# A change to a kernel

A Trainium2 kernel in raw Bass. Each change is traced through the code before it is run; then its result is given, and at the end why.

## The inputs

From the reference program:

~~~python
kernel_name = 'mk_gnn_preln_d2_gnn_r32_451b53'
~~~

The reference program's inputs, by name, type and shape:

~~~text
x: float32 [3125, 32]
src: int32 [100000]
dst: int32 [100000]
edge_attr_4: float32 [100000, 4]
L0_gnn_W1: float32 [64, 64]
L0_gnn_b1: float32 [64]
L0_gnn_W2: float32 [64, 128]
L0_gnn_b2: float32 [128]
L0_gnn_W3: float32 [128, 64]
L0_gnn_b3: float32 [64]
L0_gnn_W4: float32 [64, 32]
L0_gnn_b4: float32 [32]
~~~

## The kernel

This version passes the check below. Parts that the changes do not touch are left out, as marked.

~~~python
import numpy as np
import concourse.bass as bass
from concourse import mybir
from contextlib import ExitStack
F32 = mybir.dt.float32
BF16 = mybir.dt.bfloat16
F16 = mybir.dt.float16
I32 = mybir.dt.int32
I16 = mybir.dt.int16
ALU = mybir.AluOpType
ACT = mybir.ActivationFunctionType
AX = mybir.AxisListType
NODES, EDGES, FEAT, HID, HID2 = 3125, 100000, 32, 64, 128
P = 128
BLOCKS = -(-NODES // P)
LASTN = NODES - (BLOCKS - 1) * P
HI = BLOCKS
TILES = 4
BATCH = TILES * P
BATCHES = -(-EDGES // BATCH)
TAIL = EDGES - (BATCHES - 1) * BATCH
GB = BATCHES - P
SPAN = 64
PSPAN = 20
PCOLS = PSPAN * HI
PAD_DST = 4095
CCOLS = -(-(NODES + PSPAN) * HI // 2) * 2
SCOLS = BLOCKS * P
ITERS, ALPHA, BETA = 10, 0.1, 0.9
GAMMA = float(np.float32(BETA ** ITERS + ALPHA * sum(BETA ** i for i in range(ITERS))))
# ... lines 31 to 36 stand in the diff
    with ctx:
        def sb(name, shape, dt):
            return ctx.enter_context(nc.sbuf_tensor(name, shape, dt))
        def sem(name):
            return ctx.enter_context(nc.semaphore(name))
        def dram(name, shape, dt):
            return nc.dram_tensor(name, shape, dt, kind="Internal").ap()
        p_tab = dram("p_tab", (SCOLS, HID), F32)
# ... lines 45 to 50 stand in the diff
        key = sb("key", [P, BATCHES, TILES], F32)
        locol = sb("locol", [P, BATCHES, TILES], F16)
        relcol = sb("relcol", [P, BATCHES, TILES], I16)
        tab = sb("tab", [1, BATCHES * 4], I32)
        ident = sb("ident", [P, P], F32)
        identb = sb("identb", [P, P], BF16)
        iota_c = sb("iota_c", [P, PCOLS], F16)
        iota_l = sb("iota_l", [P, P], F16)
        iota_s = sb("iota_s", [P, SPAN], F32)
        pcol = sb("pcol", [P, 1], F32)
        w2s = sb("w2s", [P, HID2], F32)
        w3s = sb("w3s", [HID2, HID], F32)
        w4s = sb("w4s", [HID + 1, FEAT + 1], F32)
        b2c = sb("b2c", [HID2, 1], F32)
        ones1 = sb("ones1", [1, P], F32)
        b3r = sb("b3r", [1, TILES, HID], F32)
        idx = sb("idx", [P, 2, TILES], I32)
        onesb = sb("onesb", [P, 1], BF16)
        stats = sb("stats", [P, 4, BLOCKS], F32)
        class Region:
            def __init__(self, ap):
                self.ap, self.at = ap, 0
            def take(self, n):
                self.at += n
# ... lines 75 to 81 stand in the diff
        ohT = r.take(2 * BATCH).rearrange("p (s n) -> p s n", s=2)[0:SPAN]
        ohS = r.take(2 * TILES * SPAN).rearrange("p (s j n) -> p s j n", s=2, j=TILES)
        ohL = r.take(TILES * P).bitcast(BF16).rearrange("p (s j n) -> p s j n", s=2, j=TILES)
        ohC = r.take(TILES * PCOLS).bitcast(BF16).rearrange("p (s j n) -> p s j n", s=2, j=TILES)
        h1s = r.take(TILES * HID)
        h1t = r.take(2 * P)
        h2s = r.take(BATCH)
# ... lines 89 to 94 stand in the diff
        osb = [r.take(CHUNK)[0:3 * FEAT] for _ in range(2)]
        r = Region(sT[:, :])
        y3 = [r.take(BLOCKS * 3 * FEAT // 2).bitcast(BF16).rearrange("p (b k f) -> p b k f", k=3, f=FEAT) for _ in range(2)]
        yv = r.take(4 * FEAT).rearrange("p (b f) -> p b f", f=FEAT)
# ... lines 99 to 105 stand in the diff
        hT = carve(SCOLS)[0:FEAT + 1, :]
        pq = carve(SCOLS).rearrange("p (b f) -> p b f", f=2 * HID)
        lnb = carve(SCOLS)
# ... lines 109 to 111 left out
        dN = carve(1024).bitcast(I32).rearrange("p (c e) -> p c e", c=2)
# ... lines 113 to 115 left out
        relF = carve(1024).rearrange("p (c e) -> p c e", c=2)
        keyF = carve(1024).rearrange("p (c e) -> p c e", c=2)
        floF = carve(1024).rearrange("p (c e) -> p c e", c=2)
# ... lines 119 to 124 stand in the diff
        pmn = sb("pmn", [P, 4], F32)
        pmx = sb("pmx", [P, 4], F32)
        bmn = sb("bmn", [P, 2], F32)
# ... lines 128 to 130 left out
        psum = ctx.enter_context(nc.psum_tensor("psum", [P, 8, 512], F32))
        banks = [psum[:, n, :] for n in range(8)]
        H1, H1T, H2, H3, SEG, CP = banks[0], banks[1], banks[2:4], banks[4], banks[5], banks[6:8]
# ... lines 134 to 137 left out
        s_idxN, s_keyN = sem("s_idxN"), sem("s_keyN")
        s_fill, s_evac = sem("s_fill"), sem("s_evac")
# ... lines 140 to 144 left out
        ohT_made, ohS_made = sem("ohT_made"), sem("ohS_made")
        ohC_made = [sem(f"ohC_made{u}") for u in range(2)]
        cp_done = [sem(f"cp_done{u}") for u in range(2)]
        cp_added = [sem(f"cp_added{u}") for u in range(2)]
# ... lines 149 to 172 stand in the diff
        @block.sync
        def _(sp):
            xv = x[0:(BLOCKS - 1) * P, :].rearrange("(b p) f -> p b f", p=P)
            sp.dma_start(x_sb[:, 0:BLOCKS - 1, :], xv).then_inc(s_x, 16)
# ... lines 177 to 186 left out
            sp.dma_start(p_tab.rearrange("(b p) f -> p b f", p=P), pq[:, :, 0:HID]).then_inc(s_tables, 16)
            sp.dma_start(q_tab.rearrange("(b p) f -> p b f", p=P), pq[:, :, HID:2 * HID]).then_inc(s_tables, 16)
            sp.wait_ge(s_keyN, 1)
            sp.dma_start(rel_d[0:P, :], relN[:, 0, :]).then_inc(s_rel, 16)
# ... lines 191 to 196 stand in the diff
            sp.wait_ge(s_rel, 32)
            sp.wait_ge(s_tables, 48)
            def load(i, s, prev, done64):
# ... lines 200 to 203 left out
                if prev is not None:
                    sp.wait_ge(ohT_made, prev)
                sp.dma_start(relb[:, s, :], rel_d[bass.ds(i, 1), :].rearrange("o e -> (o e)").partition_broadcast(SPAN)).then_inc(rel_loaded[s], 16)
# ... lines 207 to 228 stand in the diff
            G.iota(iota_l[:, :], [[1, P]], base=0, channel_multiplier=0, allow_small_or_imprecise_dtypes=True).then_inc(s_const, 1)
            G.iota(iota_s[:, :], [[1, SPAN]], base=0, channel_multiplier=0, allow_small_or_imprecise_dtypes=True).then_inc(s_const, 1)
            G.iota(pcol[:, :], [[1, 1]], base=0, channel_multiplier=1, allow_small_or_imprecise_dtypes=True).then_inc(s_const, 1)
            G.memset(ident[:, :], 0.0).then_inc(s_const, 1)
# ... lines 233 to 240 left out
            def gather(i, s, loads, prev):
                g.wait_ge(idx_loaded[s], loads)
                if prev is not None:
                    g.wait_ge(h1_done, prev)
                g.sem_inc(gathers_begun, 1)
# ... lines 246 to 256 stand in the diff
                                   (wpq[0:FEAT, 0:HID], W1[0:FEAT, :]), (wpq[0:FEAT, HID:2 * HID], W1[FEAT:2 * FEAT, :]),
                                   (w1b[:, :], W1[FEAT:2 * FEAT, :]),
                                   (w2s[0:HID, :], W2), (w2s[HID:2 * HID, :], W2), (w3s[:, :], W3),
# ... lines 260 to 265 left out
            for f, (what, n) in enumerate(FILLS):
                act.wait_ge(s_fill, f + 1)
                bank = banks[f % 8]
                if what == "hT":
                    w = len(groups(n)) * P
                    A.activation(hT[0:FEAT, n * 512:n * 512 + w], bank[0:FEAT, 0:w], ACT.Copy).then_inc(s_evac, 1)
                elif what == "pq":
# ... lines 273 to 279 stand in the diff
            def stage1(i):
                act.wait_ge(h1_done, i + 1)
                if not isinstance(i, int) or i >= 1:
                    act.wait_ge(h1t_done, i)
                A.activation(h1s[:, :], H1[:, 0:TILES * HID], ACT.Relu).then_inc(h1_out, 1)
            def stage2(i):
                act.wait_ge(h1t_done, i + 1)
                if not isinstance(i, int) or i >= 1:
                    act.wait_ge(h2_done, i)
                A.activation(h1t[:, :], H1T[:, 0:2 * P], ACT.Copy).then_inc(h1t_out, 1)
            def stage3(i):
                act.wait_ge(h2_done, i + 1)
                if not isinstance(i, int) or i >= 1:
                    act.wait_ge(h3_done, i)
                A.activation(h2s[:, :].rearrange("p (q e) -> p q e", q=2), psum[:, 2:4, 0:256], ACT.Relu, bias=b2c[:, 0:1]).then_inc(h2_out, 1)
            def stage4(i):
                act.wait_ge(h3_done, i + 1)
# ... lines 297 to 317 stand in the diff
                    lo, hi = SPLIT[f]
                    ins = A.activation(turned_cols(w, lo * P, (hi - lo) * P)[0:k, :], bankb[4 * s + f][0:k, 0:(hi - lo) * P], ACT.Copy)
# ... lines 320 to 341 left out
            with act.Fori(0, (ITERS - 2) // 2) as m:
                for u in range(2):
                    for n in range(CHUNKS):
# ... lines 345 to 350 stand in the diff
            def link(ins):
                chain[0] += 1
                ins.then_inc(s_dve, 1)
                dve.wait_ge(s_dve, chain[0])
            def wide(ap):
                return ap.unsqueeze(2).to_broadcast([P, ap.shape[1], FEAT])
# ... lines 357 to 396 left out
            for c in range(2):
                link(V.tensor_scalar(relF[:, c, :], dN[:, c, :], bmn[:, c:c + 1], None, ALU.subtract))
                for u in range(2):
                    q = slice(u * 256, u * 256 + 256)
# ... lines 401 to 406 stand in the diff
            link(V.tensor_scalar(bmx[:, :], bmx[:, :], float(SPAN), None, ALU.is_ge))
# ... lines 408 to 413 left out
            V.memset(sT[0:HID + 1, :], 0.0).then_inc(s_clear, 1)
            half = T0 // 2 // 2 * 2
            V.memset(C[:, 0:half], 0.0).then_inc(s_clear, 1)
# ... lines 417 to 422 stand in the diff
            def is0(i, n):
                return isinstance(i, int) and i < n
            def onehots(i, s, loads):
                dve.wait_ge(rel_loaded[s], loads)
                if not is0(i, 2):
                    dve.wait_ge(h1_done, i - 1)
                V.tensor_scalar(ohT[:, s, :], relb[:, s, :], pcol[0:SPAN, 0:1], None, ALU.is_equal).then_inc(ohT_made, 1)
                if not is0(i, 2):
                    dve.wait_ge(seg_done, i - 1)
                V.tensor_tensor(ohS[:, s, :, :], iota_s[:, :].unsqueeze(1).to_broadcast([P, TILES, SPAN]),
                                relcol[:, bass.ds(i, 1), :].rearrange("p o j -> p (o j)").unsqueeze(2).to_broadcast([P, TILES, SPAN]),
                                ALU.is_equal).then_inc(ohS_made, 1)
# ... lines 435 to 455 left out
            def add_sums(i):
                b = dve.value_load(tab[0:1, bass.ds(4 * i, 1)], min_val=0, max_val=NODES - 1)
                dve.wait_ge(seg_done, i + 1)
                if not is0(i, 1):
# ... lines 460 to 480 stand in the diff
                    dve.wait_ge(turned, w - 1)
                V.tensor_copy(stage[s][:, 0:k * HI], C[:, bass.ds(w * (P * HI), k * HI)]).then_inc(staged, 1)
            def turn_out(w, s, k):
                dve.wait_ge(turned, w + 1)
                lo = SPLIT[3][0] * P
# ... lines 486 to 492 stand in the diff
            with dve.Fori(0, BLOCKS // 2 - 1) as m:
# ... lines 494 to 528 left out
            def split(y, res, dest):
# ... lines 530 to 532 left out
                return V.tensor_tensor(dest[:, :, 2, :], res, dest[:, :, 1, :], ALU.subtract)
            for k in range(3):
# ... lines 535 to 540 stand in the diff
                k = hi - lo
                rows = P if hi < BLOCKS else LASTN
# ... lines 543 to 549 left out
                def step(ins):
                    done[0] += 1
                    ins.then_inc(y_step, 1)
                    dve.wait_ge(y_step, (5 * q if not last else 5 * CHUNKS * t + n) + done[0])
                step(V.tensor_tensor(yb, rv, c, ALU.mult))
# ... lines 555 to 561 stand in the diff
                step(V.tensor_copy(dest[:, :, 0, :], yb))
                step(V.tensor_tensor(rb, yb, dest[:, :, 0, :], ALU.subtract))
# ... lines 564 to 566 left out
                new_y(0, n, n % 2, 0)
            with dve.Fori(0, (ITERS - 2) // 2) as m:
# ... lines 569 to 576 stand in the diff
            for f, (what, n) in enumerate(FILLS):
                bank = banks[f % 8]
# ... lines 579 to 584 left out
                elif what == "pq":
                    pe.wait_ge(s_evac, 7)
                    pe.wait_ge(s_wpq, 1)
                    pe.wait_ge(s_h3one, 7)
# ... lines 589 to 595 stand in the diff
                last.then_inc(s_fill, 1)
            pe.wait_ge(s_evac, PRE)
            def later(i, n):
                return not (isinstance(i, int) and i < n)
# ... lines 600 to 610 left out
            def stage2(i):
                pe.wait_ge(h1_out, i + 1)
                if later(i, 1):
                    pe.wait_ge(h1t_out, i)
                for c in range(2):
                    last = T.transpose(H1T[:, c * P:(c + 1) * P], h1s[:, c * P:(c + 1) * P], ident[:, :])
                last.then_inc(h1t_done, 1)
            def stage3(i):
                pe.wait_ge(h1t_out, i + 1)
                if later(i, 1):
                    pe.wait_ge(h2_out, i)
                for q in range(2):
# ... lines 623 to 638 stand in the diff
                if later(i, 1):
                    pe.wait_ge(seg_added, i)
                for j in range(TILES):
                    last = T.matmul(SEG[0:HID + 1, 0:SPAN], h3s[:, j, :], ohS[:, s, j, :], start=j == 0, stop=j == TILES - 1)
                last.then_inc(seg_done, 1)
            def counts(i, s):
                for u in range(2):
                    pe.wait_ge(ohC_made[u], i + 1)
                    if later(i, 1):
                        pe.wait_ge(cp_added[u], i)
# ... lines 649 to 675 stand in the diff
                    pe.wait_ge(turn_a, w - 1)
                    pe.wait_ge(turn_d, w - 1)
                v = stage[s].rearrange("p (t a) -> p t a", a=HI)
                for f, (lo, hi) in enumerate(SPLIT):
# ... lines 680 to 686 stand in the diff
                for s in range(2):
                    turn(2 * m + s, s, P)
# ... lines 689 to 741 left out
            with pe.Fori(0, (ITERS - 2) // 2) as m:
                iteration(2 * m + 1, 1)
# ... lines 744 to 749 stand in the diff
    from concourse.bass_utils import run_bass_kernel_spmd as run
    nc = bacc.Bacc("TRN2", target_bir_lowering=False, num_devices=1)
# ... lines 752 to 759 left out
~~~

## The check

Each version is built for the chip and then run in the instruction-level simulator with its race detector on. The run must end, and the outputs must be finite and agree with the reference within bounds. A version can fail by a data race, a semaphore race, a deadlock, NaN or inf, wrong values, a read of memory that it has not written, or a refusal by the build. The simulator fills memory that was never written with NaN and refuses most reads of bytes that still belong to an earlier tile. The race detector takes semaphore waits and drains, with what follows from them, as order. Queue order serves between TensorE's matmuls and transposes, except in the row-tile case below; on another engine it does not order a compute instruction's write after an earlier compute instruction's read, whatever the distance. It also counts as data races, when nothing orders them, two engines on one PSUM bank and 32-partition quadrant, reads included; two matmuls from different row tiles of one tiling mode into one bank and quadrant; and two Pool instructions in which different Q7 cores both read or both write the same 16 partitions, the cores being counted from each operand's start partition. A wait on an engine's compute instruction covers its earlier compute instructions. Most reads of SBUF or PSUM bytes last written under another tensor's name are refused, padding included.

## Change 1, to the kernel above

~~~diff
--- before.py
+++ after.py
@@ -31,6 +31,9 @@
 EPS = 1e-5
 CHUNK = 512
 CHUNKS = -(-NODES // CHUNK)
+SCANS = 4
+SCAN = -(-NODES * BLOCKS // ((ITERS - 2) * SCANS) // 2) * 2
+assert SCAN * (ITERS - 2) * SCANS <= CCOLS
 def build(nc, x, src, dst, W1, b1, W2, b2, W3, b3, W4, b4, out):
     V, A, T, G = nc.vector, nc.scalar, nc.tensor, nc.gpsimd
     ctx = ExitStack()
@@ -45,6 +48,10 @@
         q_tab = dram("q_tab", (SCOLS, HID), F32)
         idx_d = dram("idx_d", (P, BATCHES * TILES), I32)
         rel_d = dram("rel_d", (BATCHES, BATCH), I16)
+        dst_d = dram("dst_d", (BATCHES, BATCH), I32)
+        dcol_d = dram("dcol_d", (P, BATCHES * TILES), I32)
+        y_tab = dram("y_tab", (SCOLS, FEAT), F32)
+        max_d = dram("max_d", (P,), F32)
         tab_d = dram("tab_d", (BATCHES, 4), I32)
         C = sb("C", [P, CCOLS], BF16)
         sT = sb("sT", [P, SCOLS], F32)
@@ -75,7 +82,12 @@
                 assert self.at <= self.ap.shape[1], (self.at, self.ap.shape)
                 return self.ap[:, self.at - n:self.at]
         work = sb("work", [P, 6650], F32)
+        flags = sb("flags", [1, 2], I32)
+        mrow = sb("mrow", [1, P + 1], F32)
+        roff = sb("roff", [P, 1], F32)
+        gidx = sb("gidx", [P, 5, TILES], I32)
         r = Region(work[:, :])
+        grow = work[0:SPAN, 2 * TILES * HID:2 * TILES * HID + BATCH].bitcast(I32)
         gat = r.take(2 * TILES * HID).rearrange("p (s n) -> p s n", s=2)
         relb = r.take(BATCH).bitcast(I16).rearrange("p (s n) -> p s n", s=2)[0:SPAN]
         pw = r.take(2 * HID).rearrange("p (s n) -> p s n", s=2)[0:SPAN]
@@ -89,6 +101,13 @@
         h3s = r.take(TILES * (HID + 1)).rearrange("p (j n) -> p j n", j=TILES)
         r = Region(work[:, :])
         stage = [r.take(P * HI // 2).bitcast(BF16) for _ in range(2)]
+        maxima = stage[1][:, 0:SCAN]
+        ycur = stage[0].bitcast(F32)[:, 0:BLOCKS * FEAT].rearrange("p (b f) -> p b f", f=FEAT)
+        ygat = stage[0].bitcast(F32)[:, 800:800 + TILES * FEAT]
+        ylo = stage[0].bitcast(F32)[:, 1000:1000 + TILES * P].rearrange("p (j n) -> p j n", j=TILES)
+        yexp = stage[1].bitcast(F32)[:, 0:HI * FEAT].rearrange("p (a f) -> p a f", f=FEAT)
+        zrow = stage[1].bitcast(F32)[0:1, 1088:1600]
+        yhi = stage[1].bitcast(F32)[:, 800:800 + TILES * HI].rearrange("p (j n) -> p j n", j=TILES)
         x1 = r.take(BLOCKS * FEAT).rearrange("p (b f) -> p b f", f=FEAT)
         hg = r.take(BLOCKS * FEAT).rearrange("p (b f) -> p b f", f=FEAT)
         ah = r.take(BLOCKS * FEAT).rearrange("p (b f) -> p b f", f=FEAT)
@@ -99,7 +118,7 @@
         yr = r.take(4 * FEAT).rearrange("p (b f) -> p b f", f=FEAT)
         sum3 = r.take(FEAT)
         degrow = sT[0:1, :]
-        TAILF = 3 * SCOLS + 8 * 1024 + 512 + 784 + 800 + 192
+        TAILF = 3 * SCOLS + 9 * 1024 + 512 + 2 * 784 + 800 + 192
         T0 = (CCOLS - 2 * TAILF) // 2 * 2
         r = Region(C[:, T0:T0 + 2 * TAILF].bitcast(F32))
         carve = r.take
@@ -119,6 +138,8 @@
         relN = carve(512).bitcast(I16).rearrange("p (c e) -> p c e", c=2)
         srcf = carve(1024).rearrange("p (c e) -> p c e", c=2)
         idxt = carve(BATCHES * TILES).bitcast(I32).rearrange("p (g j) -> p g j", j=TILES)
+        dclF = carve(1024).rearrange("p (c e) -> p c e", c=2)
+        dcolt = carve(BATCHES * TILES).bitcast(I32).rearrange("p (g j) -> p g j", j=TILES)
         x_sb = carve(BLOCKS * FEAT).rearrange("p (b f) -> p b f", f=FEAT)
         wpq = carve(2 * HID)[0:FEAT + 1]
         w1b = carve(HID)[0:FEAT]
@@ -149,24 +170,48 @@
         h1_done, h1_out, h1t_done, h1t_out = sem("h1_done"), sem("h1_out"), sem("h1t_done"), sem("h1t_out")
         h2_done, h2_out, h3_done, h3_out = sem("h2_done"), sem("h2_out"), sem("h3_done"), sem("h3_out")
         seg_done, seg_added = sem("seg_done"), sem("seg_added")
-        s_x1pad, s_x1, s_res, s_out = sem("s_x1pad"), sem("s_x1"), sem("s_res"), sem("s_out")
+        s_gen, flag_set, turns, edges_done = sem("s_gen"), sem("flag_set"), sem("turns"), sem("edges_done")
+        scanned, s_max, s_max2, flag2_set, turns2 = sem("scanned"), sem("s_max"), sem("s_max2"), sem("flag2_set"), sem("turns2")
+        s_x1pad, s_x1, s_res, s_out, s_out2 = sem("s_x1pad"), sem("s_x1"), sem("s_res"), sem("s_out"), sem("s_out2")
         staged, turned, turn_a, turn_d = sem("staged"), sem("turned"), sem("turn_a"), sem("turn_d")
         m_done, ones_set = sem("m_done"), sem("ones_set")
         dg_done, dg_out, dg_col = sem("dg_done"), sem("dg_out"), sem("dg_col")
         v2, sd2, dmx, sdd = sem("v2"), sem("sd2"), sem("dmx"), sem("sdd")
         y_set, o_done, o_out, r_done, y_made = sem("y_set"), sem("o_done"), sem("o_out"), sem("r_done"), sem("y_made")
         y_step, gathers_begun = sem("y_step"), sem("gathers_begun")
+        y2_step = sem("y2_step")
+        NW, NC = -(-NODES // SPAN), -(-NODES // PSPAN)
+        LOADS = 3 * 16 + TILES * 16
+        PSTEP, SSTEP, CSTEP = 16 + 3, 4, 4
+        P_AT = LOADS + 2
+        MLP_AT = P_AT + NW * PSTEP
+        S_AT = MLP_AT + 8
+        K_AT = S_AT + NW * SSTEP
+        C_AT = K_AT + 6
+        TURNS = C_AT + NC * CSTEP
+        GCOL = 13
+        Y_LOADS = 2 * 16 + TILES * 16
+        YT_AT = Y_LOADS + 4
+        YTURNS = YT_AT + 2 * TILES
+        PASS = 16 + 1 + BATCHES * YTURNS + 1
+        def general(e, body_fast, body_general):
+            e.wait_ge(flag_set, 1)
+            wide_batches = e.value_load(flags[0:1, 0:1], min_val=0, max_val=1)
+            with e.If(wide_batches < 1):
+                body_fast()
+            with e.Else():
+                body_general()
         SPLIT = [(0, 6), (6, 12), (12, 18), (18, HI)]
         bankb = [b[:, :].bitcast(BF16) for b in banks]
         MB = 15
         def turned_cols(w, lo, n):
             return C[:, bass.ds(w * NODES + lo, n)]
         FILLS = [("hT", n) for n in range(7)] + [("src", c) for c in range(2)] + [("pq", n) for n in range(7)] + \
-                [(a, c) for a in ("lo", "key", "rel") for c in range(2)]
+                [(a, c) for a in ("lo", "key", "rel", "dcol") for c in range(2)]
         PQ_DONE = FILLS.index(("pq", 6)) + 1
         SRC_DONE = FILLS.index(("src", 1)) + 1
         PRE = len(FILLS)
-        NAT = {"src": srcf, "lo": floF, "key": keyF, "rel": relF}
+        NAT = {"src": srcf, "lo": floF, "key": keyF, "rel": relF, "dcol": dclF}
         def groups(n):
             return range(4 * n, min(4 * n + 4, BLOCKS))
         block = ctx.enter_context(nc.Block())
@@ -191,6 +236,10 @@
             sp.dma_start(rel_d[P:BATCHES, :], relN[0:GB, 1, :]).then_inc(s_rel, 16)
             sp.dma_start(tab_d[0:P, :], tabN[:, 0, :]).then_inc(s_tabw, 16)
             sp.dma_start(tab_d[P:BATCHES, :], tabN[0:GB, 1, :]).then_inc(s_tabw, 16)
+            sp.dma_start(dst_d[0:P, :], dN[:, 0, :]).then_inc(s_gen, 16)
+            sp.dma_start(dst_d[P:BATCHES, :], dN[0:GB, 1, :]).then_inc(s_gen, 16)
+            sp.wait_ge(s_evac, PRE)
+            sp.dma_start(dcol_d, dcolt[:, :, :].rearrange("p g j -> p (g j)")).then_inc(s_gen, 16)
             sp.wait_ge(s_tabw, 32)
             sp.dma_start(tab[:, :], tab_d.rearrange("g c -> (g c)").rearrange("(o n) -> o n", o=1)).then_inc(s_tab, 16)
             sp.wait_ge(s_tab, 16)
@@ -207,22 +256,57 @@
                 if prev is not None:
                     sp.wait_ge(h1_done, prev)
                 sp.dma_start(pw[:, s, :], p_tab[bass.ds(base, SPAN), :]).then_inc(pw_loaded[s], 16)
-            load(0, 0, None, None)
-            load(1, 1, None, None)
-            with sp.Fori(1, BATCHES // 2) as m:
-                for s in range(2):
-                    load(2 * m + s, s, 2 * m + s - 1, 64 * m)
+            def edges():
+                load(0, 0, None, None)
+                load(1, 1, None, None)
+                with sp.Fori(1, BATCHES // 2) as m:
+                    for s in range(2):
+                        load(2 * m + s, s, 2 * m + s - 1, 64 * m)
+            def edges_general():
+                sp.wait_ge(s_gen, 48)
+                with sp.Fori(0, BATCHES) as i:
+                    at = i * TURNS + 1
+                    sp.wait_ge(turns, at)
+                    sp.dma_start(idx[:, 0, :], idx_d[:, bass.ds(TILES * i, TILES)]).then_inc(turns, 16)
+                    sp.wait_ge(turns, at + 16)
+                    sp.dma_start(gidx[:, 1, :], dcol_d[:, bass.ds(TILES * i, TILES)]).then_inc(turns, 16)
+                    sp.wait_ge(turns, at + 32)
+                    sp.dma_start(grow, dst_d[bass.ds(i, 1), :].rearrange("o e -> (o e)").partition_broadcast(SPAN)).then_inc(turns, 16)
+                    with sp.Fori(0, NW) as w:
+                        sp.wait_ge(turns, at + P_AT + w * PSTEP)
+                        sp.dma_start(pw[:, 0, :], p_tab[bass.ds(w * SPAN, SPAN), :]).then_inc(turns, 16)
+            general(sp, edges, edges_general)
             sp.wait_ge(s_x1pad, 1)
             sp.dma_start(x1[:, 0:BLOCKS - 1, :], xv).then_inc(s_x1, 16)
             sp.dma_start(x1[0:LASTN, BLOCKS - 1, :], x[(BLOCKS - 1) * P:NODES, :]).then_inc(s_x1, 16)
+            sp.wait_ge(s_max, 1)
+            sp.dma_start(max_d.rearrange("(n o) -> n o", o=1), roff[:, 0:1]).then_inc(s_max2, 16)
+            sp.wait_ge(s_max2, 16)
+            sp.dma_start(mrow[:, 1:P + 1], max_d.rearrange("(o n) -> o n", o=1)).then_inc(s_max2, 16)
             for n in range(CHUNKS):
                 sp.wait_ge(s_res, n + 1)
                 lo, hi = 4 * n, min(4 * n + 4, BLOCKS)
                 if hi < BLOCKS:
-                    sp.dma_start(out[lo * P:hi * P, :].rearrange("(b p) f -> p b f", p=P), x1[:, lo:hi, :]).then_inc(s_out, 16)
+                    sp.dma_start(out[lo * P:hi * P, :].rearrange("(b p) f -> p b f", p=P), ycur[:, lo:hi, :]).then_inc(s_out, 16)
                 else:
-                    sp.dma_start(out[lo * P:NODES, :], x1[0:LASTN, lo, :]).then_inc(s_out, 16)
+                    sp.dma_start(out[lo * P:NODES, :], ycur[0:LASTN, lo, :]).then_inc(s_out, 16)
             sp.wait_ge(s_out, 16 * CHUNKS)
+            sp.wait_ge(flag2_set, 1)
+            large = sp.value_load(flags[0:1, 1:2], min_val=0, max_val=1)
+            with sp.If(large > 0):
+                with sp.Fori(0, ITERS + 1) as t:
+                    sp.wait_ge(turns2, t * PASS + 1)
+                    sp.dma_start(y_tab.rearrange("(b p) f -> p b f", p=P), ycur).then_inc(turns2, 16)
+                    with sp.Fori(0, BATCHES) as i:
+                        at = t * PASS + 17 + i * YTURNS + 1
+                        sp.wait_ge(turns2, at)
+                        sp.dma_start(gidx[:, 0, :], idx_d[:, bass.ds(TILES * i, TILES)]).then_inc(turns2, 16)
+                        sp.wait_ge(turns2, at + 16)
+                        sp.dma_start(gidx[:, 1, :], dcol_d[:, bass.ds(TILES * i, TILES)]).then_inc(turns2, 16)
+                sp.wait_ge(turns2, (ITERS + 1) * PASS + 1)
+                sp.dma_start(out[0:(BLOCKS - 1) * P, :].rearrange("(b p) f -> p b f", p=P), ycur[:, 0:BLOCKS - 1, :]).then_inc(s_out2, 16)
+                sp.dma_start(out[(BLOCKS - 1) * P:NODES, :], ycur[0:LASTN, BLOCKS - 1, :]).then_inc(s_out2, 16)
+                sp.wait_ge(s_out2, 32)
         @block.gpsimd
         def _(g):
             G.iota(iota_c[:, :], [[1, PCOLS]], base=0, channel_multiplier=0, allow_small_or_imprecise_dtypes=True).then_inc(s_const, 1)
@@ -246,11 +330,30 @@
                 for j in range(TILES):
                     G.indirect_dma_start(out=gat[:, s, j * HID:(j + 1) * HID], out_offset=None, in_=q_tab,
                                          in_offset=bass.IndirectOffsetOnAxis(ap=idx[:, s, j:j + 1], axis=0)).then_inc(landed[s], 16)
-            gather(0, 0, 16, None)
-            gather(1, 1, 16, None)
-            with g.Fori(1, BATCHES // 2) as m:
-                for s in range(2):
-                    gather(2 * m + s, s, 16 * m + 16, 2 * m + s - 1)
+            def edges():
+                gather(0, 0, 16, None)
+                gather(1, 1, 16, None)
+                with g.Fori(1, BATCHES // 2) as m:
+                    for s in range(2):
+                        gather(2 * m + s, s, 16 * m + 16, 2 * m + s - 1)
+            def edges_general():
+                with g.Fori(0, BATCHES) as i:
+                    g.wait_ge(turns, i * TURNS + 1 + 48)
+                    g.sem_inc(gathers_begun, 1)
+                    for j in range(TILES):
+                        G.indirect_dma_start(out=gat[:, 0, j * HID:(j + 1) * HID], out_offset=None, in_=q_tab,
+                                             in_offset=bass.IndirectOffsetOnAxis(ap=idx[:, 0, j:j + 1], axis=0)).then_inc(turns, 16)
+            general(g, edges, edges_general)
+            g.wait_ge(flag2_set, 1)
+            large = g.value_load(flags[0:1, 1:2], min_val=0, max_val=1)
+            with g.If(large > 0):
+                with g.Fori(0, ITERS + 1) as t:
+                    with g.Fori(0, BATCHES) as i:
+                        g.wait_ge(turns2, t * PASS + 17 + i * YTURNS + 1 + 32)
+                        g.sem_inc(gathers_begun, 1)
+                        for j in range(TILES):
+                            G.indirect_dma_start(out=ygat[:, j * FEAT:(j + 1) * FEAT], out_offset=None, in_=y_tab,
+                                                 in_offset=bass.IndirectOffsetOnAxis(ap=gidx[:, 1, j:j + 1], axis=0)).then_inc(turns2, 16)
         @block.scalar
         def _(act):
             for dst_ap, src_ap in ((wpq[FEAT:FEAT + 1, 0:HID], b1.rearrange("(o n) -> o n", o=1)),
@@ -273,7 +376,7 @@
                     k = len(groups(n))
                     A.activation(pq[:, 4 * n:4 * n + k, :], bank[:, 0:k * P].rearrange("p (b f) -> p b f", f=P), ACT.Copy).then_inc(s_evac, 1)
                 else:
-                    dest = {"src": idxt, "lo": locol, "key": key, "rel": relcol}[what]
+                    dest = {"src": idxt, "lo": locol, "key": key, "rel": relcol, "dcol": dcolt}[what]
                     gc = P if n == 0 else GB
                     A.activation(dest[:, n * P:n * P + gc, :].rearrange("p g j -> p j g"),
                                  bank[:, :].rearrange("p (j g) -> p j g", j=TILES)[:, :, 0:gc], ACT.Copy).then_inc(s_evac, 1)
@@ -297,21 +400,35 @@
                 if not isinstance(i, int) or i >= 1:
                     act.wait_ge(seg_done, i)
                 A.activation(h3s[:, :, 0:HID], H3[:, 0:TILES * HID].rearrange("p (j f) -> p j f", f=HID), ACT.Relu).then_inc(h3_out, 1)
-            stage1(0)
-            stage2(0)
-            stage3(0)
-            stage1(1)
-            stage4(0)
-            stage2(1)
-            stage3(1)
-            with act.Fori(1, BATCHES // 2) as m:
-                for s in range(2):
-                    i = 2 * m + s
-                    stage1(i)
-                    stage4(i - 1)
-                    stage2(i)
-                    stage3(i)
-            stage4(BATCHES - 1)
+            def edges():
+                stage1(0)
+                stage2(0)
+                stage3(0)
+                stage1(1)
+                stage4(0)
+                stage2(1)
+                stage3(1)
+                with act.Fori(1, BATCHES // 2) as m:
+                    for s in range(2):
+                        i = 2 * m + s
+                        stage1(i)
+                        stage4(i - 1)
+                        stage2(i)
+                        stage3(i)
+                stage4(BATCHES - 1)
+            def edges_general():
+                with act.Fori(0, BATCHES) as i:
+                    at = i * TURNS + 1 + MLP_AT
+                    act.wait_ge(turns, at)
+                    A.activation(h1s, H1[:, 0:TILES * HID], ACT.Relu).then_inc(turns, 1)
+                    act.wait_ge(turns, at + 2)
+                    A.activation(h1t, H1T[:, 0:2 * P], ACT.Copy).then_inc(turns, 1)
+                    act.wait_ge(turns, at + 4)
+                    A.activation(h2s.rearrange("p (q e) -> p q e", q=2), psum[:, 2:4, 0:256], ACT.Relu, bias=b2c[:, 0:1]).then_inc(turns, 1)
+                    act.wait_ge(turns, at + 6)
+                    A.activation(h3s[:, :, 0:HID], H3[:, 0:TILES * HID].rearrange("p (j f) -> p j f", f=HID), ACT.Relu).then_inc(turns, 1)
+            general(act, edges, edges_general)
+            act.wait_ge(edges_done, 1)
             def turn_out(w, s, k):
                 act.wait_ge(turned, w + 1)
                 for f in range(3):
@@ -345,6 +462,11 @@
                         chunk_out(2 * m + 1 + u, n, (1 + u + n) % 2)
             for n in range(CHUNKS):
                 chunk_out(ITERS - 1, n, (ITERS - 1 + n) % 2)
+            act.wait_ge(flag2_set, 1)
+            large = act.value_load(flags[0:1, 1:2], min_val=0, max_val=1)
+            with act.If(large > 0):
+                act.wait_ge(dmx, 2)
+                A.activation(stats[:, 1, :], stats[:, 0, :], ACT.Sqrt).then_inc(sdd, 1)
         @block.vector
         def _(dve):
             chain = [0]
@@ -401,6 +523,7 @@
                     link(V.tensor_scalar(keyF[:, c, q], dN[:, c, q], pmn[:, 2 * c + u:2 * c + u + 1], float(HI), ALU.subtract, ALU.mult))
             V.tensor_copy(relN, relF).then_inc(s_idxN, 1)
             V.tensor_tensor(keyF, keyF, aN, ALU.add).then_inc(s_idxN, 1)
+            V.tensor_scalar(dclF, dN, float(SCOLS - 1), None, ALU.min).then_inc(s_idxN, 1)
             link(V.tensor_tensor(pmx[:, :], pmx[:, :], pmn[:, :], ALU.subtract))
             link(V.tensor_tensor(bmx[:, :], bmx[:, :], bmn[:, :], ALU.subtract))
             link(V.tensor_scalar(pfl[:, :], pmx[:, :], float(PSPAN), None, ALU.is_ge))
@@ -417,6 +540,7 @@
             dve.wait_ge(s_evac, PRE)
             dve.wait_ge(s_tables, 48)
             dve.wait_ge(s_rel, 32)
+            dve.wait_ge(s_gen, 48)
             V.memset(C[:, T0:CCOLS], 0.0).then_inc(s_clear, 1)
             dve.wait_ge(s_clear, 4)
             dve.wait_ge(s_tab, 16)
@@ -460,21 +584,76 @@
                     dve.wait_ge(seg_added, i)
                 w = sT[0:HID + 1, bass.ds(b, SPAN)]
                 V.tensor_tensor(w, SEG[0:HID + 1, 0:SPAN], w, ALU.add).then_inc(seg_added, 1)
-            onehots(0, 0, 16)
-            count_onehots(0, 0)
-            onehots(1, 1, 16)
-            count_onehots(1, 1)
-            add_counts(0)
-            add_sums(0)
-            with dve.Fori(1, BATCHES // 2) as m:
-                for s in range(2):
-                    i = 2 * m + s
-                    onehots(i, s, 16 * m + 16)
-                    count_onehots(i, s)
-                    add_counts(i - 1)
-                    add_sums(i - 1)
-            add_counts(BATCHES - 1)
-            add_sums(BATCHES - 1)
+            def edges():
+                onehots(0, 0, 16)
+                count_onehots(0, 0)
+                onehots(1, 1, 16)
+                count_onehots(1, 1)
+                add_counts(0)
+                add_sums(0)
+                with dve.Fori(1, BATCHES // 2) as m:
+                    for s in range(2):
+                        i = 2 * m + s
+                        onehots(i, s, 16 * m + 16)
+                        count_onehots(i, s)
+                        add_counts(i - 1)
+                        add_sums(i - 1)
+                add_counts(BATCHES - 1)
+                add_sums(BATCHES - 1)
+                dve.wait_ge(cp_added[1], BATCHES)
+                dve.wait_ge(seg_added, BATCHES)
+            def edges_general():
+                wcol = ohS[0:SPAN, 1, 0, 0:1]
+                with dve.Fori(0, BATCHES) as i:
+                    at = i * TURNS + 1
+                    dve.wait_ge(turns, at + LOADS + 1)
+                    V.tensor_copy(wcol, pcol[0:SPAN, 0:1]).then_inc(turns, 1)
+                    with dve.Fori(0, NW) as w:
+                        dve.wait_ge(turns, at + P_AT + w * PSTEP + 16)
+                        V.tensor_scalar(ohT[:, 0, :], grow, wcol, None, ALU.is_equal).then_inc(turns, 1)
+                        dve.wait_ge(turns, at + P_AT + w * PSTEP + 18)
+                        V.tensor_scalar(wcol, wcol, float(SPAN), None, ALU.add).then_inc(turns, 1)
+                    dve.wait_ge(turns, at + MLP_AT + 7)
+                    V.memset(roff[:, :], 0.0).then_inc(turns, 1)
+                    tcol = gidx[:, 1, :].unsqueeze(2).to_broadcast([P, TILES, SPAN])
+                    with dve.Fori(0, NW) as w:
+                        dve.wait_ge(turns, at + S_AT + w * SSTEP)
+                        V.scalar_tensor_tensor(out=ohS[:, 0, :, :], in0=iota_s[:, :].unsqueeze(1).to_broadcast([P, TILES, SPAN]),
+                                               scalar=roff[:, 0:1], in1=tcol, op0=ALU.add, op1=ALU.is_equal).then_inc(turns, 1)
+                        dve.wait_ge(turns, at + S_AT + w * SSTEP + 2)
+                        v = sT[0:HID + 1, bass.ds(w * SPAN, SPAN)]
+                        V.tensor_tensor(v, SEG[0:HID + 1, 0:SPAN], v, ALU.add).then_inc(turns, 1)
+                        dve.wait_ge(turns, at + S_AT + w * SSTEP + 3)
+                        V.tensor_scalar(roff[:, :], roff[:, :], float(SPAN), None, ALU.add).then_inc(turns, 1)
+                    dve.wait_ge(turns, at + K_AT)
+                    V.tensor_scalar(gidx[:, 2, :], idx[:, 0, :], 7, None, ALU.arith_shift_right).then_inc(turns, 1)
+                    dve.wait_ge(turns, at + K_AT + 1)
+                    V.tensor_scalar(gidx[:, 3, :], idx[:, 0, :], P - 1, None, ALU.bitwise_and).then_inc(turns, 1)
+                    dve.wait_ge(turns, at + K_AT + 2)
+                    gkey = gidx[:, 4, :].bitcast(F32)
+                    V.tensor_scalar(gkey, gidx[:, 1, :], float(HI), None, ALU.mult).then_inc(turns, 1)
+                    dve.wait_ge(turns, at + K_AT + 3)
+                    V.tensor_tensor(gkey, gkey, gidx[:, 2, :], ALU.add).then_inc(turns, 1)
+                    dve.wait_ge(turns, at + K_AT + 4)
+                    V.tensor_tensor(ohL[:, 0, :, :], iota_l[:, :].unsqueeze(1).to_broadcast([P, TILES, P]),
+                                    gidx[:, 3, :].unsqueeze(2).to_broadcast([P, TILES, P]), ALU.is_equal).then_inc(turns, 1)
+                    dve.wait_ge(turns, at + K_AT + 5)
+                    V.memset(roff[:, :], 0.0).then_inc(turns, 1)
+                    with dve.Fori(0, NC) as w:
+                        dve.wait_ge(turns, at + C_AT + w * CSTEP)
+                        for j in range(TILES):
+                            last = V.tensor_scalar(ohC[:, 0, j, :], iota_c[:, :], roff[:, 0:1], gkey[:, j:j + 1], ALU.add, ALU.is_equal)
+                        last.then_inc(turns, 1)
+                        dve.wait_ge(turns, at + C_AT + w * CSTEP + 2)
+                        v = C[:, bass.ds(w * PCOLS, PCOLS)]
+                        V.tensor_tensor(v, CP[0][:, 0:PCOLS], v, ALU.add).then_inc(turns, 1)
+                        dve.wait_ge(turns, at + C_AT + w * CSTEP + 3)
+                        V.tensor_scalar(roff[:, :], roff[:, :], float(PCOLS), None, ALU.add).then_inc(turns, 1)
+                dve.wait_ge(turns, BATCHES * TURNS + 1)
+            V.tensor_reduce(flags[:, 0:1], tab[:, :].rearrange("o (g c) -> o g c", c=4)[:, :, 3], AX.X, ALU.max).then_inc(flag_set, 1)
+            dve.sem_inc(turns, 1)
+            general(dve, edges, edges_general)
+            dve.sem_inc(edges_done, 1)
             V.memset(x1[:, BLOCKS - 1, :], 0.0).then_inc(s_x1pad, 1)
             def copy_block(w, s, k):
                 if later(w, 2):
@@ -486,7 +665,6 @@
                 V.tensor_copy(turned_cols(w, lo, NODES - lo)[0:k, :], bankb[4 * s + 3][0:k, 0:NODES - lo]).then_inc(turn_d, 1)
             def later(w, n):
                 return not (isinstance(w, int) and w < n)
-            dve.wait_ge(cp_added[1], BATCHES)
             copy_block(0, 0, P)
             copy_block(1, 1, P)
             turn_out(0, 0, P)
@@ -535,6 +713,8 @@
                 q = slice(k * FEAT, (k + 1) * FEAT)
                 V.tensor_copy(sum3[q, :], ident[q, q]).then_inc(ones_set, 1)
             split(tmpf, tmpg, y3[0]).then_inc(y_set, 1)
+            dve.wait_ge(y_set, 1)
+            V.memset(maxima, 0.0).then_inc(scanned, 1)
             def new_y(t, n, par, src_par, last=False):
                 q = CHUNKS * t + n
                 lo, hi = 4 * n, min(4 * n + 4, BLOCKS)
@@ -555,7 +735,7 @@
                 if last:
                     V.tensor_tensor(yb, yb, hg[0:rows, lo:hi, :], ALU.add).then_inc(y_made, 1)
                     dve.wait_ge(y_made, q + 1)
-                    V.tensor_tensor(x1[0:rows, lo:hi, :], x1[0:rows, lo:hi, :], yb, ALU.add).then_inc(s_res, 1)
+                    V.tensor_tensor(ycur[0:rows, lo:hi, :], x1[0:rows, lo:hi, :], yb, ALU.add).then_inc(s_res, 1)
                     return
                 step(V.tensor_tensor(yb, yb, ah[0:rows, lo:hi, :], ALU.add))
                 dest = y3[1 - src_par][0:rows, lo:hi]
@@ -569,8 +749,70 @@
                 for u in range(2):
                     for n in range(CHUNKS):
                         new_y(2 * m + 1 + u, n, (1 + u + n) % 2, (1 + u) % 2)
+                        if n < SCANS:
+                            at = (2 * m + u) * SCANS + n
+                            dve.wait_ge(scanned, at + 1)
+                            V.tensor_tensor(maxima, maxima, C[:, bass.ds(at * SCAN, SCAN)], ALU.max).then_inc(scanned, 1)
+            dve.wait_ge(scanned, (ITERS - 2) * SCANS + 1)
+            V.tensor_reduce(roff[:, :], maxima, AX.X, ALU.max).then_inc(s_max, 1)
             for n in range(CHUNKS):
                 new_y(ITERS - 1, n, (ITERS - 1 + n) % 2, (ITERS - 1) % 2, last=True)
+                if n == 2:
+                    dve.wait_ge(s_max2, 32)
+                    link(V.tensor_reduce(mrow[:, 0:1], mrow[:, 1:P + 1], AX.X, ALU.max))
+                    V.tensor_scalar(flags[:, 1:2], mrow[:, 0:1], 256.0, None, ALU.is_ge).then_inc(flag2_set, 1)
+            def passes(t, final=False):
+                with dve.Fori(0, BATCHES) as i:
+                    at = t * PASS + 17 + i * YTURNS + 1 + Y_LOADS
+                    dve.wait_ge(turns2, at)
+                    V.tensor_scalar(gidx[:, 2, :], gidx[:, 0, :], 7, None, ALU.arith_shift_right).then_inc(turns2, 1)
+                    dve.wait_ge(turns2, at + 1)
+                    V.tensor_scalar(gidx[:, 3, :], gidx[:, 0, :], P - 1, None, ALU.bitwise_and).then_inc(turns2, 1)
+                    dve.wait_ge(turns2, at + 2)
+                    V.tensor_tensor(ylo, iota_l[:, :].unsqueeze(1).to_broadcast([P, TILES, P]),
+                                    gidx[:, 3, :].unsqueeze(2).to_broadcast([P, TILES, P]), ALU.is_equal).then_inc(turns2, 1)
+                    dve.wait_ge(turns2, at + 3)
+                    V.tensor_tensor(yhi, iota_l[:, 0:HI].unsqueeze(1).to_broadcast([P, TILES, HI]),
+                                    gidx[:, 2, :].unsqueeze(2).to_broadcast([P, TILES, HI]), ALU.is_equal).then_inc(turns2, 1)
+                    for j in range(TILES):
+                        dve.wait_ge(turns2, at + 4 + 2 * j)
+                        V.tensor_tensor(yexp, yhi[:, j, :].unsqueeze(2).to_broadcast([P, HI, FEAT]),
+                                        ygat[:, j * FEAT:(j + 1) * FEAT].unsqueeze(1).to_broadcast([P, HI, FEAT]), ALU.mult).then_inc(turns2, 1)
+                dve.wait_ge(turns2, (t + 1) * PASS)
+            dve.wait_ge(flag2_set, 1)
+            large = dve.value_load(flags[0:1, 1:2], min_val=0, max_val=1)
+            with dve.If(large > 0):
+                dve.wait_ge(s_out, 16 * CHUNKS)
+                sums = [psum[:, 0, 0:GCOL * FEAT].rearrange("p (b f) -> p b f", f=FEAT),
+                        psum[:, 1, 0:(HI - GCOL) * FEAT].rearrange("p (b f) -> p b f", f=FEAT)]
+                parts = [(sums[0], 0, GCOL), (sums[1], GCOL, HI)]
+                link(V.memset(zrow, 0.0))
+                link(V.memset(ycur, 1.0))
+                link(V.memset(ycur[:, BLOCKS - 1, :], 0.0))
+                link(V.memset(ycur[0:LASTN, BLOCKS - 1, :], 1.0))
+                dve.sem_inc(turns2, 1)
+                passes(0)
+                for v, lo, hi in parts:
+                    link(V.tensor_scalar(stats[:, 0, lo:hi], v[:, :, 0], 1.0, None, ALU.max))
+                V.memset(roff[:, :], 0.0).then_inc(dmx, 1)
+                dve.wait_ge(sdd, 2)
+                link(V.reciprocal(stats[:, 2, :], stats[:, 1, :]))
+                link(V.scalar_tensor_tensor(out=c1, in0=dinv, scalar=BETA, in1=dinv, op0=ALU.mult, op1=ALU.mult))
+                link(V.tensor_scalar(cf, dinv, BETA / GAMMA, None, ALU.mult))
+                link(V.tensor_tensor(ah, hg, wide(dinv), ALU.mult))
+                link(V.tensor_scalar(ycur, ah, GAMMA / ALPHA, None, ALU.mult))
+                V.tensor_scalar(ah, ah, GAMMA, None, ALU.mult).then_inc(turns2, 1)
+                with dve.Fori(1, ITERS) as t:
+                    passes(t)
+                    for k, (v, lo, hi) in enumerate(parts):
+                        V.tensor_tensor(ycur[:, lo:hi, :], v, wide(c1[:, lo:hi]), ALU.mult).then_inc(y2_step, 1)
+                    dve.wait_ge(y2_step, 2 * t)
+                    V.tensor_tensor(ycur, ycur, ah, ALU.add).then_inc(turns2, 1)
+                passes(ITERS)
+                for k, (v, lo, hi) in enumerate(parts):
+                    link(V.tensor_tensor(ycur[:, lo:hi, :], v, wide(cf[:, lo:hi]), ALU.mult))
+                link(V.tensor_tensor(ycur, ycur, hg, ALU.add))
+                V.tensor_tensor(ycur, ycur, x1, ALU.add).then_inc(turns2, 1)
         @block.tensor
         def _(pe):
             pe.wait_ge(s_const, 8)
@@ -589,7 +831,7 @@
                     for k, b in enumerate(groups(n)):
                         last = T.matmul(bank[:, k * P:(k + 1) * P], hT[:, b * P:(b + 1) * P], wpq[:, :], start=True, stop=True)
                 else:
-                    pe.wait_ge(s_idxN, {"src": 1, "lo": 2, "rel": 3, "key": 4}[what])
+                    pe.wait_ge(s_idxN, {"src": 1, "lo": 2, "rel": 3, "key": 4, "dcol": 5}[what])
                     gc = P if n == 0 else GB
                     for j in range(TILES):
                         last = T.transpose(bank[:, j * P:j * P + gc], NAT[what][0:gc, n, j * P:(j + 1) * P], ident[0:gc, 0:gc])
@@ -623,16 +865,18 @@
                     last = T.matmul(H2[q][:, 0:256], w2s[q * HID:(q + 1) * HID, :], h1t[q * HID:(q + 1) * HID, :],
                                     start=True, stop=True)
                 last.then_inc(h2_done, 1)
-            def stage4(i):
-                pe.wait_ge(h2_out, i + 1)
-                if later(i, 1):
-                    pe.wait_ge(h3_out, i)
+            def third_layer():
                 T.matmul(H3[:, 0:TILES * HID], ones1[:, :], b3r[:, :, :].rearrange("o j f -> o (j f)"), start=True, stop=False, skip_group_check=True)
                 for j in range(TILES):
                     q, c = j % 2, j // 2
                     last = T.matmul(H3[:, j * HID:(j + 1) * HID], h2s[:, q * 256 + c * P:q * 256 + (c + 1) * P], w3s[:, :],
                                     start=False, stop=True, skip_group_check=True)
-                last.then_inc(h3_done, 1)
+                return last
+            def stage4(i):
+                pe.wait_ge(h2_out, i + 1)
+                if later(i, 1):
+                    pe.wait_ge(h3_out, i)
+                third_layer().then_inc(h3_done, 1)
             def stage5(i, s):
                 pe.wait_ge(h3_out, i + 1)
                 pe.wait_ge(ohS_made, i + 1)
@@ -649,27 +893,61 @@
                     for j in (2 * u, 2 * u + 1):
                         last = T.matmul(CP[u][:, 0:PCOLS], ohL[:, s, j, :], ohC[:, s, j, :], start=j == 2 * u, stop=j == 2 * u + 1)
                     last.then_inc(cp_done[u], 1)
-            stage1(0, 0, 16, 64)
-            stage2(0)
-            stage3(0)
-            counts(0, 0)
-            stage1(1, 1, 16, 64)
-            stage4(0)
-            stage2(1)
-            stage5(0, 0)
-            stage3(1)
-            counts(1, 1)
-            with pe.Fori(1, BATCHES // 2) as m:
-                for s in range(2):
-                    i = 2 * m + s
-                    stage1(i, s, 16 * m + 16, 64 * m + 64)
-                    stage4(i - 1)
-                    stage2(i)
-                    stage5(i - 1, 1 - s)
-                    stage3(i)
-                    counts(i, s)
-            stage4(BATCHES - 1)
-            stage5(BATCHES - 1, 1)
+            def edges():
+                stage1(0, 0, 16, 64)
+                stage2(0)
+                stage3(0)
+                counts(0, 0)
+                stage1(1, 1, 16, 64)
+                stage4(0)
+                stage2(1)
+                stage5(0, 0)
+                stage3(1)
+                counts(1, 1)
+                with pe.Fori(1, BATCHES // 2) as m:
+                    for s in range(2):
+                        i = 2 * m + s
+                        stage1(i, s, 16 * m + 16, 64 * m + 64)
+                        stage4(i - 1)
+                        stage2(i)
+                        stage5(i - 1, 1 - s)
+                        stage3(i)
+                        counts(i, s)
+                stage4(BATCHES - 1)
+                stage5(BATCHES - 1, 1)
+            def edges_general():
+                with pe.Fori(0, BATCHES) as i:
+                    at = i * TURNS + 1
+                    pe.wait_ge(turns, at + LOADS)
+                    T.matmul(H1[:, 0:TILES * HID], ident[:, :], gat[:, 0, :], start=True, stop=False, skip_group_check=True).then_inc(turns, 1)
+                    with pe.Fori(0, NW) as w:
+                        pe.wait_ge(turns, at + P_AT + w * PSTEP + 17)
+                        for j in range(TILES):
+                            last = T.matmul(H1[:, j * HID:(j + 1) * HID], ohT[:, 0, j * P:(j + 1) * P], pw[:, 0, :],
+                                            start=False, stop=False, skip_group_check=True)
+                        last.then_inc(turns, 1)
+                    pe.wait_ge(turns, at + MLP_AT + 1)
+                    for c in range(2):
+                        last = T.transpose(H1T[:, c * P:(c + 1) * P], h1s[:, c * P:(c + 1) * P], ident[:, :])
+                    last.then_inc(turns, 1)
+                    pe.wait_ge(turns, at + MLP_AT + 3)
+                    for q in range(2):
+                        last = T.matmul(H2[q][:, 0:256], w2s[q * HID:(q + 1) * HID, :], h1t[q * HID:(q + 1) * HID, :], start=True, stop=True)
+                    last.then_inc(turns, 1)
+                    pe.wait_ge(turns, at + MLP_AT + 5)
+                    third_layer().then_inc(turns, 1)
+                    with pe.Fori(0, NW) as w:
+                        pe.wait_ge(turns, at + S_AT + w * SSTEP + 1)
+                        for j in range(TILES):
+                            last = T.matmul(SEG[0:HID + 1, 0:SPAN], h3s[:, j, :], ohS[:, 0, j, :], start=j == 0, stop=j == TILES - 1)
+                        last.then_inc(turns, 1)
+                    with pe.Fori(0, NC) as w:
+                        pe.wait_ge(turns, at + C_AT + w * CSTEP + 1)
+                        for j in range(TILES):
+                            last = T.matmul(CP[0][:, 0:PCOLS], ohL[:, 0, j, :], ohC[:, 0, j, :], start=j == 0, stop=j == TILES - 1)
+                        last.then_inc(turns, 1)
+            general(pe, edges, edges_general)
+            pe.wait_ge(edges_done, 1)
             def turn(w, s, k):
                 pe.wait_ge(staged, w + 1)
                 if later(w, 2):
@@ -680,7 +958,6 @@
                     for a in range(lo, hi):
                         last = T.transpose(bankb[4 * s + f][0:k, (a - lo) * P:(a - lo + 1) * P], v[:, 0:k, a], identb[:, :])
                 last.then_inc(turned, 1)
-            pe.wait_ge(seg_added, BATCHES)
             turn(0, 0, P)
             turn(1, 1, P)
             with pe.Fori(1, BLOCKS // 2) as m:
@@ -744,6 +1021,22 @@
                 iteration(2 * m + 2, 0)
             iteration(ITERS - 1, (ITERS - 1) % 2)
             gather_groups(ITERS - 1, CHUNKS - 1, (ITERS + CHUNKS) % 2)
+            pe.wait_ge(flag2_set, 1)
+            large = pe.value_load(flags[0:1, 1:2], min_val=0, max_val=1)
+            with pe.If(large > 0):
+                with pe.Fori(0, ITERS + 1) as t:
+                    pe.wait_ge(turns2, t * PASS + 1 + 16)
+                    for k in range(2):
+                        last = T.matmul(banks[k][:, :], ones1[:, :], zrow[0:1, :], start=True, stop=False, skip_group_check=True)
+                    last.then_inc(turns2, 1)
+                    with pe.Fori(0, BATCHES) as i:
+                        at = t * PASS + 17 + i * YTURNS + 1 + YT_AT
+                        for j in range(TILES):
+                            pe.wait_ge(turns2, at + 2 * j + 1)
+                            for k, (lo, hi) in enumerate(((0, GCOL), (GCOL, HI))):
+                                last = T.matmul(banks[k][:, 0:(hi - lo) * FEAT], ylo[:, j, :], yexp[:, lo:hi, :].rearrange("p a f -> p (a f)"),
+                                                start=False, stop=False, skip_group_check=True)
+                            last.then_inc(turns2, 1)
 _INS = ["x", "src", "dst"] + [f"L0_gnn_{a}{n}" for n in range(1, 5) for a in "Wb"]
 def kernel(**inputs):
     import concourse.bacc as bacc
~~~

### Trace

1. Hunks in order.
- Constants SCANS=4, SCAN, an assert against CCOLS.
- DRAM dst_d, dcol_d, y_tab, max_d.
- SBUF flags, mrow, roff, gidx; `grow` aliases work.
- Views maxima, ycur, ygat, ylo, yexp, zrow, yhi inside stage[0] and stage[1].
- TAILF grows; carves dclF and dcolt.
- New semaphores, `general`, FILLS with "dcol".
- SP: dst_d and dcol_d stores, two edge paths, max_d round trip, output from ycur, tail branch.
- Pool: two edge paths, tail gathers.
- ACT: dcol evacuation, two paths, edges_done wait, tail Sqrt.
- DVE: dclF, s_gen wait, two paths, flag reduction, scan of C, ycur result, flag2, tail passes.
- PE: dcol fills, third_layer, two paths, edges_done wait, tail matmuls.

2. Constants. BATCHES=196, BLOCKS=HI=25, SCOLS=3200. CCOLS = 2·ceil(3145·25/2) = 78626. SCAN: -78125//32 = -2442, //2 = -1221, so 2442. 2442·32 = 78144 ≤ 78626, so the assert holds, and the 78125 turned columns are covered.

3. Tail carve. New takes are 1024 (dclF) and 196·4=784 (dcolt); TAILF grows by 1024+784. It becomes 9600+9216+512+1568+800+192 = 21888, T0 = 78626-43776 = 34850. Memsets use T0 symbolically. The growth matches the takes.

4. SBUF bytes, padded to 32 each as a pessimistic guess. C 157280, sT 12800, work 26624: 196704. key 3136, locol and relcol 3136, tab 3136: 206112. ident and identb 768, iota_c 1024, iota_l, iota_s 512, pcol 32: 208448. w2s, w3s, w4s 928, b2c 32, ones1 512, b3r 1024, idx 32, onesb 32, stats 416: 211424. pmn, pmx, bmn, bmx, pfl 160: 211584. New: flags 32, mrow 544, roff 32, gidx 96: 212288. The Trainium skill's SBUF page gives about 208 KiB usable, about 212800. It fits by about 500 bytes; lines 128 to 130 hold only a few small tensors by the names used. Narrow, but it closes.

5. dcol fills. DVE's order on s_idxN is relN (3), keyF (4), dclF (5); PE waits `"dcol": 5`. FILLS has 7+2+7+8=24 entries, PRE=24, and ACT counts one s_evac per entry. dclF reads all dN rows, as relF already does, so the bytes are initialised. ACT writes dcolt for g 0..127 and 128..195, all 784 columns. SP stores it after `sp.wait_ge(s_evac, PRE)`.

6. Does `V.memset(C[:, T0:CCOLS], 0.0)` overtake the new readers? dN and dcolt are read by three DMAs on s_gen, total 48; `dve.wait_ge(s_gen, 48)` stands directly before it, and 48 is the full total, so the DMA page's shared-semaphore hazard does not apply. PE's read of dclF is covered by s_evac PRE. SP's new wait on PRE needs only ACT and PE fills, whose inputs come from earlier SP loads; tab follows and DVE asks for it only after s_clear. No cycle.

7. Flag. tab arrives under s_tab 16, which DVE waits on. The reduction writes flags[:,0:1] and increments flag_set; every engine waits `flag_set, 1` before value_load. Column 3 comes from left-out lines (357-396, 408-413); the printed pfl and `ALU.is_ge` show a width test already existed. Could the padding at PAD_DST=4095 raise it for batch 195? Unseen; even if so the general path is meant to be right, so that path needs its own check.

8. General path counts. LOADS=112, P_AT=114, NW=49, MLP_AT=114+931=1045, S_AT=1053, K_AT=1249, C_AT=1255, TURNS=1255+157·4=1883. Batch 0 at=1: DVE's sem_inc gives 1; idx to 17, dcol 33, dst 49; Pool waits 49, four gathers bring 113 = at+112. PE waits at+112, makes 114; DVE at+113 makes 115 = at+P_AT. Window 0: SP +16, DVE at +16, PE at +17, DVE at +18, total 19. After 49: at+1045; ACT/PE alternate eight steps, where step 8 is the roff memset at +7. Windows of 4, six K steps, windows of 4: at+1883. The last wait, 196·1883+1, matches. Each step has one permitted actor. No mismatch.

9. Fast path wiring. The fast bodies hold the old statements. DVE ends with waits on cp_added[1] and seg_added at 196, then `dve.sem_inc(edges_done,1)`; PE's removed `seg_added` wait is replaced by edges_done. DVE's waits precede the increment on its sequencer, so SEG and CP reads are complete before PE reuses banks. ACT's reads of H1..H3 are complete through h3_out, which PE waits in stage5. The x1 pad memset (over ohC) follows cp_done and seg_done waits. Closed.

10. maxima is stage[1], f32 columns 1600..2820 of work. PE's reads of stage[1] end with `turned`, which DVE's turn_out waits on. tmpf and tmpg are defined in left-out lines; if they lie there, `dve.wait_ge(y_set, 1)` orders the memset after split. x1 begins at 3200, so no overlap.

11. Scan. The memset makes scanned 1; at=(2m+u)·4+n. m=0,u=0,n=0: wait 1, becomes 2. m=1,u=1,n=3: at=15, wait 16. Last m=3,u=1,n=3: at=31, wait 32, becomes 33; the reduction waits 33. Columns 31·2442..78143 lie in C and were zeroed or turned. ACT wrote parts of C: PE waited on turn_a before multiplying, and DVE waits on PE in new_y (exact lines left out), so the order follows transitively. PE only reads C concurrently, in SBUF, no conflict. Stale partitions 53..127 of the last block hold ordinary counts, finite.

12. roff → max_d → mrow. SP waits s_max 1, then s_max2 16, then loads mrow[1:129]; DVE waits 32 at n==2. SP meets these before any s_res wait, so no deadlock. flags[:,1:2] is another word than the one read earlier. Simple-graph multiplicities must reach 256 for `large`; unlikely for 100000 edges over 3125 nodes.

13. ycur is stage[0] columns 0..799, free after the turns and `split`. Good.

14. Unexecuted branch operands: shifts and masks are int32 to int32; two pointer scalars roff and gkey are both F32, as the Vector page requires; VectorE takes one PSUM operand each; matmul widths are 256, 64, 500, 512, 416, 384, within one bank; operand dtypes pair F32 with F32 and BF16 with BF16. Tail counts: Y_LOADS=96, YT_AT=100, YTURNS=108, PASS=21186; pass 0 starts from sem_inc 1, +16, PE +1 gives 18 = 17+1, consistent. Waits of 369069 and 233047 are large.

15. Weighing: on the fast path, with the tail branch not taken, no printed line breaks order, shape or count. The riskiest new access is the scan of C into maxima over the stage memory, closed by `dve.wait_ge(y_set, 1)` and `dve.wait_ge(scanned, at + 1)`. Remaining doubts are the narrow SBUF room and the large wait values. Forecast: it passes.

Verdict before the run: it passes the check (chance of passing: 77 in 100).

### Result

The version passed the check.

## Why change 1 passed

A near version was refused by the build:

~~~text
AssertionError: Cannot rearrange SBTensorHandle or PSumTensorHandle across different partitions
  line 1047, in kernel: build(nc, *args, result)
  line 215, in build: @block.sync
  line 280, in _: sp.dma_start(max_d, roff[:, 0:1].rearrange("p o -> (p o)")).then_inc(s_max2, 16)
~~~

From that version to this one (the hunks that bear on the fault; 5 others are left out):

~~~diff
--- before.py
+++ after.py
@@ -278,5 +281,5 @@
             sp.dma_start(x1[0:LASTN, BLOCKS - 1, :], x[(BLOCKS - 1) * P:NODES, :]).then_inc(s_x1, 16)
             sp.wait_ge(s_max, 1)
-            sp.dma_start(max_d, roff[:, 0:1].rearrange("p o -> (p o)")).then_inc(s_max2, 16)
+            sp.dma_start(max_d.rearrange("(n o) -> n o", o=1), roff[:, 0:1]).then_inc(s_max2, 16)
             sp.wait_ge(s_max2, 16)
             sp.dma_start(mrow[:, 1:P + 1], max_d.rearrange("(o n) -> o n", o=1)).then_inc(s_max2, 16)
~~~

The near version was refused while SP's block was being built, at `roff[:, 0:1].rearrange("p o -> (p o)")`: by the message, an SBUF handle cannot be rearranged across partitions. That rule comes from the message. It agrees with the Trainium skill's SBUF page, where a compute operand's partitions come from dim 0 alone, and with its DMA page, where the DGE takes the partition from dim 0 only.

Storing one value per partition into a flat DRAM row is where the near version broke at the build. The passing line is `sp.dma_start(max_d.rearrange("(n o) -> n o", o=1), roff[:, 0:1])`. It leaves the SBUF operand as 128 partitions by 1 and reshapes the DRAM side, which has no partitions. The return load `mrow[:, 1:P + 1]` also reshapes only `max_d`; `sp.wait_ge(s_max2, 16)` puts the store before it, and DVE's wait for 32 covers both.

The five other hunks between the two versions are not printed, and the refusal came at the build, so nothing of the near version was run. The passing version's scan has 32 DVE steps of SCAN=2442 columns. In the passing version `dve.wait_ge(scanned, at + 1)` orders each update of `maxima`, and `dve.wait_ge(y_set, 1)` precedes its memset. Whether the tail branch or the general edge path ran is not shown.

On a chip. No chip run of this version is shown, and a pass in the simulator leaves that open.

The trace in hindsight. No step's conclusion is shown false. Step 6 was too narrow in saying that the inputs of the fills come from earlier SP loads: PE's fills also wait on DVE through `s_idxN`, and `wpq` is filled from ACT's block. No printed wait makes either depend on `tab`, so its "No cycle" stands. Step 12 traced the `max_d` round trip and its semaphores, but never tested whether the store's operand shapes were legal, which is what the near version's refusal turned on. Steps 10 and 11 settled the scan: 32 updates from 1 to 33, last columns 75702 to 78143, below 78626. Steps 4, 7, 10 and 11 leaned on left-out lines for some small tensors, tabN, tmpf and the PE waits in `new_y`; step 3 matched only the growth of TAILF to the new takes, since some older takes are left out. Step 12's "unlikely" for a multiplicity of 256 and step 4's padding were guesses. The pass settles that the SBUF room suffices for this build; it does not show that the large `turns` and `turns2` wait values were ever reached.

To carry over. When a change moves a [P, 1] SBUF column to a flat DRAM row, check that only the DRAM side is reshaped, since folding the partition dim of an SBUF handle was refused at the build.
